# A change to a kernel

A Trainium2 kernel in raw Bass. Each change is traced through the code before it is run; then its result is given, and at the end why.

## The inputs

The reference program's inputs, by name, type and shape:

~~~text
x: float32 [8, 256, 128]
cond_8: float32 [8, 8]
L0_cond_weight: float32 [8, 128, 128]
L0_cond_mask: float32 [128, 128]
L0_cond_bias: float32 [128]
L0_ffn_gate_w: float32 [128, 8]
L0_ffn_Wg: float32 [8, 128, 352]
L0_ffn_Wu: float32 [8, 128, 352]
L0_ffn_Wd: float32 [8, 352, 128]
L0_ffn_Sg: float32 [128, 176]
L0_ffn_Su: float32 [128, 176]
L0_ffn_Sd: float32 [176, 128]
L1_cond_skill_gate: float32 [8, 128, 512]
L1_cond_skill_up: float32 [8, 128, 512]
L1_cond_skill_down: float32 [8, 512, 128]
L1_cond_shared_gate: float32 [128, 512]
L1_cond_shared_up: float32 [128, 512]
L1_cond_shared_down: float32 [512, 128]
L1_ffn_in_proj_w: float32 [384, 128]
L1_ffn_in_proj_b: float32 [384]
L1_ffn_out_proj_w: float32 [128, 128]
L1_ffn_out_proj_b: float32 [128]
L1_ffn_ln1_g: float32 [128]
L1_ffn_ln1_b: float32 [128]
L1_ffn_ln2_g: float32 [128]
L1_ffn_ln2_b: float32 [128]
L1_ffn_wg: float32 [128, 8]
L1_ffn_w1: float32 [8, 128, 512]
L1_ffn_b1: float32 [8, 512]
L1_ffn_w2: float32 [8, 512, 128]
L1_ffn_b2: float32 [8, 128]
~~~

## The kernel

This version passes the check below. Parts that the changes do not touch are left out, as marked.

~~~python
from contextlib import ExitStack
import concourse.bass as bass
from concourse import mybir
import numpy as np
ALU = mybir.AluOpType
ACT = mybir.ActivationFunctionType
AX = mybir.AxisListType
F32 = mybir.dt.float32
F32R = mybir.dt.float32r
F16 = mybir.dt.float16
BF16 = mybir.dt.bfloat16
I32 = mybir.dt.int32
U32 = mybir.dt.uint32
P = 128
B, N, D = 8, 256, 128
T = B * N
NT = T // P
E = 8
# ... lines 19 to 21 left out
SG_COLS = 2 * FA + 64 + FB
# ... lines 23 to 25 left out
H, HD = 4, 32
G, GN = 16, 16
SUB, SN = 4, 4
SUBT = 32
# ... lines 30 to 33 left out
EPS = 1e-5
TO_TILE = 1.5 * 2.0 ** 30
SKILL_SCALE = 1.0 / 12.0
BLK = 4
NB = NT // BLK
# ... lines 39 to 67 left out
def block_kernel(nc, xT_d, x_d, cond_d, condk_d, cw_d, cmask_d, cbias_d, vecs_d, const_d, gate_d, wgu_d, wd_d,
                 sgu_d, sd_d, wexp_d, wsh_d, w1_d, w2_d, b1_d, b2_d, wqkv_d, wo_d, bqkv_d, wg_d, cols1_d, out_d):
    with ExitStack() as ctx:
        def sb(name, shape, dt=F32):
            return ctx.enter_context(nc.sbuf_tensor(name, shape, dt))
        def sem(name):
            return ctx.enter_context(nc.semaphore(name))
        bank = [ctx.enter_context(nc.psum_tensor(f"bank{i}", [P, 512], F32)) for i in range(8)]
# ... lines 76 to 80 left out
        y_bc = sb("y_bc", [P, B * E])
        cw = sb("cw", [P, 2, E, P])
        condk = sb("condk", [P, 16 + SUBT])
        cbias = sb("cbias", [P, 1])
        vecs = sb("vecs", [P, 4, P])
        cbias_bc, bo_bc, g2_bc, n2_bc = (vecs[:, i, :] for i in range(4))
        const = sb("const", [P, CONST_W])
        gate_w = sb("gate_w", [P, E])
        sgu = sb("sgu", [P, SG_COLS])
        sd = sb("sd", [P, 2, D])
        wk = [sb(f"wk{k}", [P, 3 * F1]) for k in range(2)]
        wsh = sb("wsh", [P, 3 * F1])
# ... lines 93 to 98 left out
        wg = sb("wg", [P, E])
# ... lines 100 to 105 left out
        lg = sb("lg", [P, NT, E])
# ... lines 107 to 110 left out
        t8 = sb("t8", [P, NT, E])
# ... lines 112 to 137 left out
        cmask, kron = acts[:, 0], acts[:, 1]
# ... lines 139 to 152 left out
        cols1 = sb("cols1", [P, 2])
# ... lines 154 to 158 left out
        zS = h0r[:].rearrange("p t d -> p (t d)")
# ... lines 160 to 174 left out
        vv = xs
# ... lines 176 to 195 stand in the diff
        rowm = {n: sb(n + "_b", [P, P], BF16) for n in ("row_before", "row_same", "row_same_before")}
        tsum = sb("tsum", [P, E])
        tsum_b = sb("tsum_b", [P, G, E], BF16)
        exb = sb("exb", [P, G, E], BF16)
        gk = sb("gk", [P, G, E])
        sm1 = sb("sm1", [P, 6, G])
        gkT = sb("gkT", [P, P])
        base = xs
        macc = batches(acts[:, 0:2].rearrange("p a n -> p (a n)"))
        fin = batches(acts[:, 2:4].rearrange("p a n -> p (a n)"))
        nrm2 = batches(wk[0][:, 0:1024])
# ... lines 207 to 222 left out
        x1g = sb("x1g", [P, G, D])
        cblk = sb("cblk", [P, G, D])
        s_xT, s_cond, s_const, s_sh, s_exp0, s_fold, s_wsh, s_attw = (
# ... lines 226 to 232 stand in the diff
            sem(n) for n in ("cond_weights_in", "cond_mixer_ready", "cond_weights_masked", "cond_weights_product",
                             "cond_weights_by_vector", "cond_weights_by_scalar"))
        s_h0p, s_r0p, s_h0, s_h0r, s_h0st, s_lgp = (
            sem(n) for n in ("h0T_product", "h0_rows_turned", "h0T_ready",
                             "h0_rows_ready", "h0_rows_stored", "logits_product"))
        s_ssu, s_sde = sem("shared_up_copied"), sem("shared_down_copied")
        s_pool = sem("pool_chain")
        s_castb, s_taken, s_pre, s_dlt, s_edl, s_onehot, s_tab, s_slots = (
            sem(n) for n in ("constants_cast", "taken_ready", "prefix_product", "gap_ready",
                             "gap_exp", "onehots_ready", "slot_table_product", "slots_ready"))
        s_cd, s_ce, s_cr = sem("cond_gap_ready"), sem("cond_exp"), sem("cond_router_ready")
# ... lines 244 to 249 left out
        s_xg = [sem(f"xg_in{i}") for i in range(4)]
# ... lines 251 to 263 left out
        s_dhi = [sem(f"down_hi{k}") for k in range(3)]
        s_dlo = [sem(f"down_lo{k}") for k in range(2)]
        s_lo0, s_hhi, s_hlo = sem("first_lo"), sem("gemma_hid_hi"), sem("gemma_hid_lo")
        s_x1lo, s_b1w2 = sem("x1T_lo_ready"), sem("b1_w2_terms")
        s_gu1, s_gl, s_m1, s_dn, s_z = (
            sem(n) for n in ("gemma_gu", "gelu_ready", "gemma_hid", "gemma_down", "z_ready"))
        s_zs = sem("z_by_subgroup")
        s_kz0, s_bq, s_qkp, s_qk, s_kk, s_ka = (
            sem(n) for n in ("kz_zeroed", "bq_scaled", "qk_product", "q_ready", "keys_ready_vector", "keys_ready_scalar"))
        s_S, s_V, s_shift, s_vv, s_exp, s_rd, s_pn, s_pz, s_O = (
            sem(n) for n in ("scores_product", "v_product", "scores_shifted", "v_ready", "probs_exp",
# ... lines 275 to 291 stand in the diff
        shared_bank = [(0, 1, 2) if blk % 2 == 0 else (3, 6, 7) for blk in range(NB)]
        down_bank = lambda j: 0 if isinstance(j, int) and j == SLOT_TILES - 1 else 7
        block = ctx.enter_context(nc.Block())
        def store_out(engine, batches_of_groups, members, stored):
            for q in batches_of_groups:
                if q < NB - 1:
                    engine.wait_ge(s_fo, q + 1)
                for j in members:
                    g = BLK * q + j
                    if q == NB - 1:
                        engine.wait_ge(s_fov, j + 1)
# ... lines 303 to 323 stand in the diff
            sp.dma_start(b2[:], b2_d).then_inc(s_fold, 16)
            sp.dma_start(wsh[:], wsh_d).then_inc(s_wsh, 16)
            sp.dma_start(wqkv[:], wqkv_d).then_inc(s_attw, 16)
            sp.dma_start(wo[:], wo_d).then_inc(s_attw, 16)
# ... lines 328 to 333 stand in the diff
            sp.wait_ge(s_cr, 1)
# ... lines 335 to 364 left out
            with sp.Fori(0, B // 2 - 1) as bp:
                for u in range(2):
# ... lines 367 to 373 stand in the diff
            store_out(sp, range(0, NB - 2), range(BLK), s_fst)
# ... lines 375 to 378 left out
        def _(pool):
            nc.gpsimd.memset(hid[:], 0.0).then_inc(s_hpad, 1)
            pool.wait_ge(s_const, 16)
            nc.gpsimd.tensor_copy(before_b[:], K("before")).then_inc(s_castb, 1)
            nc.gpsimd.tensor_copy(ones_b[:], K("ones")).then_inc(s_castb, 1)
            nc.gpsimd.tensor_copy(ident_b[:], K("ident")).then_inc(s_castb, 1)
            nc.gpsimd.tensor_copy(mask_b[:], K("mask").unsqueeze(1).broadcast_to([P, H, P])).then_inc(s_castb, 1)
            for n in rowm:
                nc.gpsimd.tensor_copy(rowm[n][:], K(n)).then_inc(s_castb, 1)
# ... lines 388 to 394 stand in the diff
                nc.gpsimd.tensor_tensor(t, sdn[:, BLK * (blk % 2):BLK * (blk % 2) + BLK], t, ALU.add).then_inc(s_xs, 1)
            shared_rows = (slice(0, FA), slice(64, 64 + FB))
# ... lines 397 to 432 left out
            def split_lo(b, k, which, hi, lo, hi_ready, lo_ready):
                pool.wait_ge(hi_ready[k], b + 1)
                nc.gpsimd.tensor_tensor(lo[k][:], wk[k][:, which], hi[k][:].bitcast(F32), ALU.subtract).then_inc(lo_ready[k], 1)
# ... lines 436 to 439 left out
            for b in range(1, B):
                split_lo(b, 1, slice(0, 2 * F1), w_hi, w_lo, s_whi, s_wlo)
                for k in range(2):
                    split_lo(b, k, slice(2 * F1, 3 * F1), d_hi, d_lo, s_dhi, s_dlo)
                if b + 2 < B:
# ... lines 445 to 463 stand in the diff
                    link(nc.gpsimd.tensor_scalar(z, z, -0.5, 1.5, ALU.mult, ALU.add))
                    link(nc.gpsimd.tensor_tensor(w, w, z, ALU.mult))
            def rows(vec):
# ... lines 467 to 480 stand in the diff
                pool.wait_ge(s_part, E // 2 * (g + 1))
                t = part[:, g % 4 - 1:g % 4 + 1]
                link(nc.gpsimd.tensor_tensor(t[:, :, 0:2], t[:, :, 0:2], t[:, :, 2:4], ALU.add))
                nc.gpsimd.tensor_tensor(t[:, :, 0], t[:, :, 0], t[:, :, 1], ALU.add).then_inc(s_psum, 1)
                if g in (BLK + 1, 2 * BLK + 1, G - 1):
                    q = min(g // BLK - 1, NB - 2)
                    pool.wait_ge(s_seed2, q + 1)
                    scale_and_shift(q).then_inc(s_rs2, 1)
                if g % BLK == 3 and g > BLK:
                    q = g // BLK - 1
                    pool.wait_ge(s_nr2, BLK * (q + 1))
                    link(nc.gpsimd.tensor_tensor(nrg2[:, q % 2], nrm2[:, q % 2], rows(g2_bc), ALU.mult))
                    if q == 0:
                        pool.wait_ge(s_xb, 1)
                    if q >= 2:
                        pool.wait_ge(s_fst[q % 2], 16 * BLK * (q // 2))
# ... lines 497 to 505 stand in the diff
                                     bias=cbias[:]).then_inc(s_h0, 1)
# ... lines 507 to 514 left out
            act.wait_ge(s_small, 32)
# ... lines 516 to 654 left out
            act.wait_ge(s_dn, 6 * B)
# ... lines 656 to 662 stand in the diff
                act.wait_ge(s_qkp, blk + 1)
                nc.scalar.activation(qT[:, c], bank[2 * (blk % 2)][:], ACT.Identity,
                                     bias=bq_s[:], scale=HD ** -0.5).then_inc(s_qk, 1)
                act.wait_ge(s_kz0, G)
                for h in range(2):
                    a = HD * h
                    nc.scalar.activation(
                        kz[a:a + HD, BLK * blk:BLK * blk + BLK, :, h, :].rearrange("p g s k -> p (g s) k"),
                        bank[2 * (blk % 2) + 1][a:a + HD, :].rearrange("p (t k) -> p t k", k=HD),
                        ACT.Identity, bias=bqkv[a:a + HD, 1:2]).then_inc(s_ka, 1)
# ... lines 673 to 675 left out
            def exponent(blk):
                act.wait_ge(s_shift, blk + 1)
                t = pr[:, blk % 2].rearrange("p j k -> p (j k)")
                nc.scalar.activation(t, t, ACT.Exp).then_inc(s_exp, 1)
            def values_out(blk):
# ... lines 681 to 684 left out
                for s in range(SUB):
                    nc.scalar.activation(rows_of_s[:, :, s, :], bank[s][:, 0:P].rearrange("p (t n) -> p t n", n=SN), ACT.Identity,
# ... lines 687 to 700 stand in the diff
            exponent(0)
# ... lines 702 to 710 left out
            normalise1(0)
# ... lines 712 to 720 stand in the diff
            nc.scalar.activation(gkT[:], bank[3][:, 0:P], ACT.Copy).then_inc(s_gkT, 1)
            def normalise2(q):
                act.wait_ge(s_rs2, q + 1)
                if q >= 2:
# ... lines 725 to 731 stand in the diff
                                     bank[4 + blk][:].rearrange("p (g d) -> p g d", g=BLK), ACT.Copy).then_inc(s_base, 1)
            base_copy(0)
            act.wait_ge(s_gk, 1)
            for g in range(G):
                act.wait_ge(s_ym, g + 1)
                if g >= 4:
                    act.wait_ge(s_acc, g - 3)
                for e in range(E // 2):
                    nc.scalar.activation(part[:, g % 4, e], bank[2 * (g % 4) + 1][:, D * e:D * e + D], ACT.Copy,
                                         scale=gk[:, g, E // 2 + e:E // 2 + e + 1]).then_inc(s_part, 1)
# ... lines 742 to 751 left out
        def _(pe):
            ident = K("ident")
            mm = nc.tensor.matmul
# ... lines 755 to 759 left out
            def keep_warm(count, target, source):
                for _ in range(count):
                    mm(target[:], source[:, 0:P], source[:, 0:BLK * P], start=True, stop=True)
            mask_flat = mask_b[:].rearrange("p h k -> p (h k)")
            zeros = hid[:].rearrange("p a n -> p (a n)")
            def cond_weights():
                for i in range(2):
                    pe.wait_ge(s_cwm, i + 1)
                    for half in range(2):
                        for b in range(4):
                            for a in range(0, P, SUBT):
                                ins = mm(bank[6 + half][a:a + SUBT, P * b:P * b + P],
                                         kron[:, P * (2 * i + half) + SUBT * b:P * (2 * i + half) + SUBT * b + SUBT],
                                         cwm[:, i, 4 * a:4 * a + P], start=(i == 0 and b == 0), stop=(i == 1), skip_group_check=True)
                        if i == 1:
                            ins.then_inc(s_wp, 1)
            def h0_columns(blk):
                pe.wait_ge(s_wbv if blk < 2 else s_wba, blk % 2 + 1)
                for b in (2 * blk, 2 * blk + 1):
                    last = mm(bank[blk][:, N * (b % 2):N * (b % 2) + N], wbt[:, b, :], xT[:, N * b:N * b + N],
                              start=True, stop=True)
                last.then_inc(s_h0p, 1)
            def h0_of_tiles(blk):
                for i in range(BLK):
# ... lines 784 to 790 stand in the diff
            pe.wait_ge(s_xT, 16)
# ... lines 792 to 807 stand in the diff
                mm(bank[4][:, 128:256], before_b[:], taken[:].rearrange("p t e -> p (t e)"), start=True, stop=True)
                mm(bank[4][:, 256:384], ones_b[:], taken[:].rearrange("p t e -> p e t"),
# ... lines 810 to 819 left out
            def shared_down(blk):
# ... lines 821 to 826 left out
                for i in range(BLK):
                    mm(bank[5][:, P * i:P * i + P], sact[:, blk % 2, 0, P * i:P * i + P], sd[:, 0], start=True, stop=False)
                    last = mm(bank[5][:, P * i:P * i + P], sact[0:64 + FB, blk % 2, 1, P * i:P * i + P], sd[0:64 + FB, 1],
                              start=False, stop=True)
                last.then_inc(s_sdp, 1)
            def slot_table(k):
                pe.wait_ge(s_ohx, 1)
                pe.wait_ge(s_onehot, 2 * k + 3)
                for i in range(NT * k, NT * k + NT):
                    last = mm(bank[5][:, 0:SLOT_TILES], ohlo[:, :, i], ohhi[:, :, i], start=(i == 0), stop=(i == 2 * NT - 1),
# ... lines 837 to 849 stand in the diff
            slot_table(0)
            slot_table(1)
            pe.wait_ge(s_ssl, 5)
            keep_warm(1, bank[0], const)
            pe.wait_ge(s_slots, 1)
            shared_down(1)
            keep_warm(1, bank[0], const)
            shared_down(2)
            def turn_x(j, r4, ring, gathers):
                pe.wait_ge(s_xg[r4], gathers * 16)
# ... lines 860 to 938 left out
            def gemma_down(b, hh, first):
# ... lines 940 to 947 left out
                for c in range(2):
# ... lines 949 to 951 left out
                    mm(o, d_hi[k][:, a:a + P], hb_hi[:, hh % 2, n], start=(hh == 0 and c == 0), stop=False,
                       skip_group_check=True)
# ... lines 954 to 984 left out
            gemma_down(B - 1, 4, False)
# ... lines 986 to 992 stand in the diff
                    pe.wait_ge(s_qk, blk - 1)
# ... lines 994 to 996 left out
                for i in range(2):
                    last = mm(bank[2 * (blk % 2) + i][:], wqkv[:, D * i:D * i + D], zS[:, 512 * blk:512 * blk + 512],
# ... lines 999 to 1038 left out
            def project(q):
                if q < 2:
                    pe.wait_ge(s_vv, NB)
                if q >= 2:
                    pe.wait_ge(s_res, q - 1)
                for j in range(BLK):
                    mm(bank[4 + q % 2][:, P * j:P * j + P], group(zT, BLK * q + j), ident, start=(j == 0), stop=False,
                       skip_group_check=True)
                pe.wait_ge(s_ae, SUB * (q + 1))
                for j in range(BLK):
                    last = mm(bank[4 + q % 2][:, P * j:P * j + P], attT[:, q % 2, P * j:P * j + P], wo[:], start=False,
# ... lines 1050 to 1074 stand in the diff
            qkv(2)
# ... lines 1076 to 1080 left out
            project(0)
            values(1)
            project(1)
# ... lines 1084 to 1111 stand in the diff
            mm(bank[2][:, 0:P], rowm["row_same"][:], flat(exb), start=False, stop=False)
            mm(bank[2][:, 0:P], rowm["row_same_before"][:], flat(oh1b), start=False, stop=True).then_inc(s_loc, 1)
            keep_warm(3, bank[3], mask_flat)
            pe.wait_ge(s_gk, 1)
            pe.transpose(bank[3][:, 0:P], flat(gk), ident).then_inc(s_gkp, 1)
            pe.wait_ge(s_gkT, 1)
            pe.wait_ge(s_cblk, 1)
            for blk in range(NB):
                for j in range(BLK):
                    last = mm(bank[4 + blk][:, P * j:P * j + P], gkT[:], cblk[:, BLK * blk + j], start=False, stop=True,
                              skip_group_check=True)
# ... lines 1123 to 1133 left out
        def _(dve):
            v = nc.vector
            chain = [0]
            def link(ins):
                chain[0] += 1
                ins.then_inc(s_dve, 1)
                dve.wait_ge(s_dve, chain[0])
            def row(ap, n):
                return ap.unsqueeze(1).broadcast_to([P, n, ap.shape[-1]])
            def col(ap, n=E):
                return ap.unsqueeze(2).broadcast_to([P, ap.shape[-1], n])
            def first_max(vals, n, top, index, onehot, tmp, steps=K("iota")[:, 0:E]):
                link(v.tensor_reduce(top, vals, AX.X, ALU.max))
                link(v.tensor_tensor(tmp, vals, col(top), ALU.is_lt))
                link(v.scalar_tensor_tensor(out=tmp, in0=tmp, scalar=float(E), in1=row(steps, n),
                                            op0=ALU.mult, op1=ALU.add))
                link(v.tensor_reduce(index, tmp, AX.X, ALU.min))
                link(v.tensor_tensor(onehot, row(steps, n), col(index), ALU.is_equal))
# ... lines 1152 to 1191 stand in the diff
            for i in range(2):
                v.tensor_copy(wbt[:, 2 * i:2 * i + 2].rearrange("p b d -> p (b d)"), bank[6][:, N * i:N * i + N]).then_inc(s_wbv, 1)
            dve.wait_ge(s_small, 32)
            for blk in (1, 3):
                dve.wait_ge(s_h0p, blk + 1)
# ... lines 1197 to 1203 stand in the diff
            dve.wait_ge(s_lgp, NB + 1)
# ... lines 1205 to 1207 left out
            first_max(logit, NT, mtop[0][:], itop[0][:], oh[0][:], t8[:], steps)
            link(v.scalar_tensor_tensor(out=logit, in0=oh[0][:], scalar=-BIG, in1=logit, op0=ALU.mult, op1=ALU.add))
            first_max(logit, NT, mtop[1][:], itop[1][:], oh[1][:], t8[:], steps)
            v.tensor_tensor(taken[:], oh[0][:], oh[1][:], ALU.add).then_inc(s_taken, 1)
            v.tensor_tensor(dlt[:], mtop[1][:], mtop[0][:], ALU.subtract).then_inc(s_dlt, 1)
# ... lines 1213 to 1300 left out
            def b1_by_w2(e, c):
# ... lines 1302 to 1304 left out
                if c == 0:
                    ins = v.tensor_scalar(out, w2_rows, b1_col, None, ALU.mult)
                else:
# ... lines 1308 to 1314 stand in the diff
                xgT_copy(j + 1, (j + 1) % 2, j >= 1)
# ... lines 1316 to 1319 left out
            for j in range(4, 6):
# ... lines 1321 to 1326 stand in the diff
                    xgT_copy(j + 1, (u + 1) % 2, True)
# ... lines 1328 to 1336 left out
            def x1_row(b, par, stored):
# ... lines 1338 to 1345 left out
                for i in range(2):
                    t = b * 2 + i
                    dve.wait_ge(s_half, b * 2 + i + 1)
                    ins = v.scalar_tensor_tensor(out=x1t[:, par, i], in0=yg[:, par, i, 1], scalar=stored["p"](1, t),
# ... lines 1350 to 1378 left out
            def gemma_hid(b, hh, ring):
# ... lines 1380 to 1385 left out
                if k < 2:
                    w = cwt[:, k, b:b + 1] if isinstance(b, int) else cwt[:, k, bass.ds(b, 1)]
                    ins = v.scalar_tensor_tensor(out=hid_bank[hh % 2][:], in0=gl[:, hh % 2], scalar=w,
                                                 in1=bank[2 + hh % 2][:], op0=ALU.mult, op1=ALU.mult)
                else:
                    ins = v.tensor_tensor(hid_bank[hh % 2][:], gl[:, hh % 2], bank[2 + hh % 2][:], ALU.mult)
# ... lines 1392 to 1413 left out
            dve.sem_inc(s_x1, 1)
            x1_lo(0, 0)
            for k, raw in enumerate((*wk, wsh)):
                dve.wait_ge(s_dhi[k], 1)
                v.tensor_tensor(d_lo[k][:], raw[:, 2 * F1:], d_hi[k][:].bitcast(F32), ALU.subtract).then_inc(s_lo0, 1)
# ... lines 1419 to 1422 left out
                dve_row(bp * 2 + 1, 1, bp * 64 + 64, bp * 2 + 1)
# ... lines 1424 to 1430 stand in the diff
                dve.wait_ge(s_kz0, G)
# ... lines 1432 to 1438 left out
            def shift_scores(blk):
# ... lines 1440 to 1444 left out
                v.tensor_tensor(pr[:, blk % 2], scored, col(smax[:, blk % 2], HD), ALU.subtract).then_inc(s_shift, 1)
            def denominators(blk):
                dve.wait_ge(s_exp, blk + 1)
                link(v.tensor_reduce(den[:, blk % 2], pr[:, blk % 2], AX.X, ALU.add))
                v.reciprocal(rden[:, blk % 2], den[:, blk % 2]).then_inc(s_rd, 1)
            def turn_probs(blk):
                dve.wait_ge(s_pn, blk + 1)
                if blk >= 2:
                    dve.wait_ge(s_O, blk - 1)
# ... lines 1454 to 1474 stand in the diff
            keys_out(2)
# ... lines 1476 to 1486 left out
            residual(0)
# ... lines 1488 to 1501 stand in the diff
            by_e = oh1[:].rearrange("p g e -> p e g")
# ... lines 1503 to 1505 left out
            link(v.tensor_tensor(exb[:].rearrange("p g e -> p e g"), incl[:], tot[:], ALU.subtract))
            link(v.tensor_copy(tsum_b[:], row(incl[:, :, G - 1], G)))
            dve.sem_inc(s_oh1, 1)
# ... lines 1509 to 1518 left out
            for p in range(G // 2):
# ... lines 1520 to 1524 left out
                for e in range(E // 2):
                    for g in (2 * p, 2 * p + 1):
# ... lines 1527 to 1529 left out
                        ins = v.scalar_tensor_tensor(
# ... lines 1531 to 1533 left out
                        ins.then_inc(s_dve, 1)
                dve.wait_ge(s_psum, p + 1)
                for g in (2 * p, 2 * p + 1):
                    dve.wait_ge(s_dve, chain[0] - 1 + g % 2)
                    acc = macc[:, q % 2, g % BLK]
                    v.tensor_tensor(acc, acc, part[:, g % 4, 0], ALU.add).then_inc(s_acc, 1)
# ... lines 1540 to 1550 stand in the diff
                v.tensor_tensor(nrg2[:, q % 2, j], nrm2[:, q % 2, j], g2_bc, ALU.mult).then_inc(s_dve, 1)
                chain[0] += 1
            for j in range(BLK):
                dve.wait_ge(s_dve, chain[0] - BLK + 1 + j)
                v.tensor_tensor(fin[:, q % 2, j], nrg2[:, q % 2, j], x1g[:, BLK * q + j], ALU.add).then_inc(s_fov, 1)
def kernel(**a):
# ... lines 1557 to 1573 left out
    ins = {
# ... lines 1575 to 1614 left out
~~~

## The check

Each version is built for the chip and then run in the instruction-level simulator with its race detector on. The run must end, and the outputs must be finite and agree with the reference within bounds. A version can fail by a data race, a semaphore race, a deadlock, NaN or inf, wrong values, a read of memory that it has not written, or a refusal by the build. The simulator fills memory that was never written with NaN and refuses most reads of bytes that still belong to an earlier tile. The race detector takes semaphore waits and drains, with what follows from them, as order. Queue order serves between TensorE's matmuls and transposes, except in the row-tile case below; on another engine it does not order a compute instruction's write after an earlier compute instruction's read, whatever the distance. It also counts as data races, when nothing orders them, two engines on one PSUM bank and 32-partition quadrant, reads included; two matmuls from different row tiles of one tiling mode into one bank and quadrant; and two Pool instructions in which different Q7 cores both read or both write the same 16 partitions, the cores being counted from each operand's start partition. A wait on an engine's compute instruction covers its earlier compute instructions. Most reads of SBUF or PSUM bytes last written under another tensor's name are refused, padding included.

## Change 1, to the kernel above

~~~diff
--- before.py
+++ after.py
@@ -176,20 +176,23 @@
         def batches(buffer):
             return buffer.rearrange("p (a j d) -> p a j d", a=2, j=BLK)
         attT = wk[1][:, 0:1024].rearrange("p (a n) -> p a n", a=2)
-        res = batches(wsh[:, 0:1024])
+        def four_batches(buffer):
+            return buffer.rearrange("p (a j d) -> p a j d", a=NB, j=BLK)
+        res = four_batches(zS)
         prod_flat = prod[:].rearrange("p a e d -> p (a e d)")
-        nrm = batches(prod_flat[:, 0:1024])
+        nrm = four_batches(prod_flat)
         part = prod_flat.rearrange("p (a e d) -> p a e d", a=4, e=E // 2)
-        st1 = sb("st1", [P, 2, BLK, 6])
-        mv1 = sb("mv1", [P, 2, BLK, 2])
-        var_e = sb("var_e", [P, 2, BLK])
-        rs1 = sb("rs1", [P, 2, BLK])
-        newton = sb("newton", [P, 2, BLK])
-        half_var = sb("half_var", [P, 2, BLK])
+        st1 = sb("st1", [P, NB, BLK, 6])
+        mv1 = sb("mv1", [P, NB, BLK, 2])
+        var_e = sb("var_e", [P, NB, BLK])
+        rs1 = sb("rs1", [P, NB, BLK])
+        newton = sb("newton", [P, NB, BLK])
+        half_var = sb("half_var", [P, NB, BLK])
         warm = sb("warm", [P, 1])
-        shift1 = sb("shift1", [P, 2, BLK])
+        shift1 = sb("shift1", [P, NB, BLK])
         y1T = cw[:, :, :, :].rearrange("p a e d -> p (a e) d")
-        lg1 = lg
+        logits1 = bank[2][:, 0:G * E].rearrange("p (g e) -> p g e", g=G)
+        turn_bank = [bank[i] for i in (6, 7, 0, 1)]
         e1 = lgb
         oh1 = oh[0]
         oh1b = sb("oh1b", [P, G, E], BF16)
@@ -226,7 +229,7 @@
             sem(n) for n in ("xT_in", "cond_in", "const_in", "shared_in", "experts_in",
                              "fold_in", "gemma_shared_in", "attention_in"))
         s_dve = sem("dve_chain")
-        s_condk, s_small = sem("cond_values_in"), sem("small_in")
+        s_condk, s_small, s_sgu = sem("cond_values_in"), sem("small_in"), sem("shared_gate_up_in")
         s_h0v, s_sactv = sem("h0T_ready_vector"), sem("shared_act_vector")
         s_ohx = sem("tile_onehots_by_token")
         s_cw, s_kron, s_cwm, s_wp, s_wbv, s_wba = (
@@ -275,17 +278,17 @@
                              "rden_ready", "probs_scaled", "probs_turned", "o_product"))
         s_ae, s_Y, s_res, s_YT, s_yT = (
             sem(n) for n in ("attT_ready", "proj_product", "residual_ready", "y1_turned", "y1T_ready"))
-        s_seed, s_rs1, s_nr1, s_nr1v, s_xb, s_acc, s_seed2, s_rs2, s_nr2, s_fov = (
-            sem(n) for n in ("norm1_seed", "norm1_scale_ready", "norm1_scaled", "norm1_last_scaled",
+        s_seed, s_rs1, s_nr1, s_nr1v, s_yTv, s_xb, s_acc, s_seed2, s_rs2, s_nr2, s_fov = (
+            sem(n) for n in ("norm1_seed", "norm1_scale_ready", "norm1_scaled", "norm1_last_scaled", "y1T_last_ready",
                              "x1_plus_bias", "moe_accumulated", "norm2_seed", "norm2_scale_ready",
                              "norm2_scaled", "last_final_ready"))
         s_l1, s_gap1, s_e1, s_oh1, s_loc, s_gk, s_gkp, s_gkT, s_bp, s_base = (
             sem(n) for n in ("moe_logits", "moe_gap", "moe_exp", "moe_onehot", "moe_location",
                              "moe_gates", "gates_turned", "gatesT_ready", "bias_product",
                              "base_ready"))
-        s_x1g, s_cblk, s_ym, s_fo, s_lgc, s_part, s_psum = (
+        s_x1g, s_cblk, s_ym, s_fo, s_part, s_psum = (
             sem(n) for n in ("x1_grouped_in", "cblk_ready", "moe_product", "final_ready",
-                             "moe_logits_copied", "moe_parts_ready", "moe_parts_summed"))
+                             "moe_parts_ready", "moe_parts_summed"))
         s_fsta = sem("out_stored_by_scalar")
         s_fst = [sem(f"out_stored{i}") for i in range(2)]
         group = lambda ap, g: ap[:, P * g:P * g + P]
@@ -303,21 +306,25 @@
                     engine.dma_start(out_d[:, GN * g:GN * g + GN, :], fin[:, q % 2, j, :]).then_inc(stored[q % 2], 16)
         @block.sync
         def _(sp):
+            sp.dma_start(condk[:], condk_d).then_inc(s_condk, 16)
             sp.dma_start(cw[:, 0].rearrange("p e d -> p (e d)"), cw_d).then_inc(s_cw, 16)
-            sp.dma_start(cmask, cmask_d.unsqueeze(0).broadcast_to([P // SUBT, SUBT, 512])).then_inc(s_cw, 16)
+            for i in range(4):
+                sp.dma_start(cmask[SUBT * i:SUBT * i + SUBT], cmask_d).then_inc(s_cw, 16)
             sp.dma_start(xT[:], xT_d).then_inc(s_xT, 16)
+            sp.dma_start(cbias[:], cbias_d).then_inc(s_small, 16)
+            sp.dma_start(gate_w[:], gate_d).then_inc(s_small, 16)
             sp.dma_start(const[:], const_d).then_inc(s_const, 16)
-            sp.dma_start(y_bc[:], cond_d.rearrange("b e -> (b e)").partition_broadcast(P)).then_inc(s_cond, 16)
-            sp.dma_start(vecs[:], vecs_d.partition_broadcast(P)).then_inc(s_cond, 16)
-            sp.dma_start(sgu[:], sgu_d).then_inc(s_sh, 16)
+            sp.dma_start(sgu[:], sgu_d).then_inc(s_sgu, 16)
             sp.dma_start(sd[:], sd_d).then_inc(s_sh, 16)
             sp.dma_start(xs[:], x_d.rearrange("(t p) d -> p t d", p=P)).then_inc(s_sh, 16)
+            sp.dma_start(y_bc[:], cond_d.rearrange("b e -> (b e)").partition_broadcast(P)).then_inc(s_cond, 16)
             sp.dma_start(wgu[:], wgu_d).then_inc(s_exp0, 16)
             sp.dma_start(wd[:], wd_d).then_inc(s_exp0, 16)
             for blk in range(NB):
                 sp.wait_ge(s_h0r, blk + 1)
                 sp.dma_start(h0_rows[512 * blk:512 * blk + 512, :].rearrange("(t p) d -> p t d", p=P),
                              h0r[:, BLK * blk:BLK * blk + BLK, :]).then_inc(s_h0st, 16)
+            sp.wait_ge(s_xg[1], 16)
             sp.dma_start(w12in[:, 0], w1_d).then_inc(s_fold, 16)
             sp.dma_start(w12in[:, 1], w2_d).then_inc(s_fold, 16)
             sp.dma_start(b1[:], b1_d).then_inc(s_fold, 16)
@@ -328,6 +335,7 @@
             sp.dma_start(bqkv[:], bqkv_d).then_inc(s_attw, 16)
             sp.dma_start(wg[:], wg_d).then_inc(s_attw, 16)
             sp.dma_start(cols1[:], cols1_d).then_inc(s_attw, 16)
+            sp.dma_start(vecs[:], vecs_d.partition_broadcast(P)).then_inc(s_attw, 16)
             gate_up_part, down_part = slice(0, 2 * F1), slice(2 * F1, 3 * F1)
             def load_skill(e, k, part, loaded):
                 sp.dma_start(wk[k][:, part], wexp_d[bass.ds(e, 1), :, part].rearrange("a p n -> (a p) n")).then_inc(loaded, 16)
@@ -367,7 +375,7 @@
                     row_traffic(bp * 2 + u + 1, (u + 1) % 2)
             row_traffic(B - 1, 1)
             sp.wait_ge(s_x1st, 16 * B)
-            sp.wait_ge(s_dn, 6 * B)
+            sp.wait_ge(s_gu1, 6 * B - 2)
             for l in range(B):
                 sp.dma_start(x1g[GN * l:GN * l + GN, :, :],
                              x1_rows[N * l:N * l + N, :].rearrange("(g n) d -> n g d", n=GN)).then_inc(s_x1g, 16)
@@ -388,7 +396,7 @@
             for k in range(2):
                 nc.gpsimd.tensor_copy(step_h[k], K("iota")[:, 64 * k:64 * k + 64].unsqueeze(2).broadcast_to([P, 64, 2 * NT])).then_inc(s_castb, 1)
             nc.gpsimd.tensor_copy(token_h[:], K("token").unsqueeze(1).broadcast_to([P, 2, NT])).then_inc(s_castb, 1)
-            pool.wait_ge(s_sh, 48)
+            pool.wait_ge(s_sh, 32)
             def shared_xs(blk):
                 pool.wait_ge(s_sde, blk + 1)
                 t = xs[:, BLK * blk:BLK * blk + BLK]
@@ -445,19 +453,20 @@
                     gather_results(b + 2)
                 for g in range((b - 1) * G // (B - 1), b * G // (B - 1)):
                     nc.gpsimd.memset(kz[:, g], 0.0).then_inc(s_kz0, 1)
+            pool.wait_ge(s_x1g, 16 * B)
+            pool.wait_ge(s_attw, 96)
+            nc.gpsimd.tensor_tensor(x1g[:], x1g[:], n2_bc.unsqueeze(1).broadcast_to([P, G, D]), ALU.add).then_inc(s_xb, 1)
             pool.wait_ge(s_cge, 1)
-            pool.wait_ge(s_dn, 6 * B)
+            pool.wait_ge(s_gu1, 6 * B)
             nc.gpsimd.tensor_tensor(cblk[:], c_ge[:].unsqueeze(1).broadcast_to([P, G, D]),
                                     K("own_group").unsqueeze(2).broadcast_to([P, G, D]), ALU.mult).then_inc(s_cblk, 1)
-            pool.wait_ge(s_x1g, 16 * B)
-            nc.gpsimd.tensor_tensor(x1g[:], x1g[:], n2_bc.unsqueeze(1).broadcast_to([P, G, D]), ALU.add).then_inc(s_xb, 1)
             chain = [0]
             def link(ins):
                 chain[0] += 1
                 ins.then_inc(s_pool, 1)
                 pool.wait_ge(s_pool, chain[0])
             def newton_steps(q):
-                w, z, v = rs1[:, q % 2], newton[:, q % 2], var_e[:, q % 2]
+                w, z, v = rs1[:, q], newton[:, q], var_e[:, q]
                 for _ in range(3):
                     link(nc.gpsimd.tensor_tensor(z, w, w, ALU.mult))
                     link(nc.gpsimd.tensor_tensor(z, z, v, ALU.mult))
@@ -467,14 +476,14 @@
                 return vec.unsqueeze(1).broadcast_to([P, BLK, D])
             def scale_and_shift(q):
                 newton_steps(q)
-                link(nc.gpsimd.tensor_tensor(shift1[:, q % 2], mv1[:, q % 2, :, 0], rs1[:, q % 2], ALU.mult))
-                return nc.gpsimd.tensor_scalar(shift1[:, q % 2], shift1[:, q % 2], -1.0, None, ALU.mult)
+                link(nc.gpsimd.tensor_tensor(shift1[:, q], mv1[:, q, :, 0], rs1[:, q], ALU.mult))
+                return nc.gpsimd.tensor_scalar(shift1[:, q], shift1[:, q], -1.0, None, ALU.mult)
             for blk in range(NB):
                 pool.wait_ge(s_rd, blk + 1)
                 t = pr[:, blk % 2]
                 nc.gpsimd.tensor_tensor(t, t, rden[:, blk % 2].unsqueeze(2).broadcast_to([P, BLK * H, HD]),
                                         ALU.mult).then_inc(s_pn, 1)
-            for q in range(NB - 1):
+            for q in range(NB // 2):
                 pool.wait_ge(s_seed, q + 1)
                 scale_and_shift(q).then_inc(s_rs1, 1)
             for g in range(1, G, 2):
@@ -497,9 +506,6 @@
                     nc.gpsimd.tensor_tensor(fin[:, q % 2], nrg2[:, q % 2], x1g[:, BLK * q:BLK * q + BLK], ALU.add).then_inc(s_fo, 1)
         @block.scalar
         def _(act):
-            act.dma_start(condk[:], condk_d).then_inc(s_condk, 16)
-            act.dma_start(cbias[:], cbias_d).then_inc(s_small, 16)
-            act.dma_start(gate_w[:], gate_d).then_inc(s_small, 16)
             def h0T_out(blk):
                 act.wait_ge(s_h0p, blk + 1)
                 nc.scalar.activation(h0T[:, 512 * blk:512 * blk + 512], bank[blk][:], ACT.Identity,
@@ -656,7 +662,7 @@
             nc.scalar.activation(subgroup_columns(B - 1), bank[4][:, 0:N].rearrange("p (t n) -> p t n", n=SN),
                                  ACT.Copy).then_inc(s_zs, 1)
             z_copy(B - 1)
-            act.wait_ge(s_attw, 80)
+            act.wait_ge(s_attw, 96)
             act.wait_ge(s_bq, 1)
             def qkv_out(blk):
                 c = slice(512 * blk, 512 * blk + 512)
@@ -687,14 +693,12 @@
                                          bias=bqkv[:, 2:3]).then_inc(s_ae, 1)
             def normalise1(q):
                 act.wait_ge(s_rs1, q + 1)
-                if q >= 2:
-                    act.wait_ge(s_YT, q - 1)
                 for j in range(BLK):
-                    nc.scalar.activation(nrm[:, q % 2, j], res[:, q % 2, j], ACT.Identity,
-                                         bias=shift1[:, q % 2, j:j + 1], scale=rs1[:, q % 2, j:j + 1]).then_inc(s_nr1, 1)
+                    nc.scalar.activation(nrm[:, q, j], res[:, q, j], ACT.Identity,
+                                         bias=shift1[:, q, j:j + 1], scale=rs1[:, q, j:j + 1]).then_inc(s_nr1, 1)
             def y1T_out(q):
                 act.wait_ge(s_YT, q + 1)
-                nc.scalar.activation(y1T[:, BLK * q:BLK * q + BLK], bank[6 + q % 2][:].rearrange("p (g k) -> p g k", g=BLK),
+                nc.scalar.activation(y1T[:, BLK * q:BLK * q + BLK], turn_bank[q][:].rearrange("p (g k) -> p g k", g=BLK),
                                      ACT.Identity, bias=cols1[:, 1:2], scale=cols1[:, 0:1]).then_inc(s_yT, 1)
             qkv_out(0)
             qkv_out(1)
@@ -712,9 +716,7 @@
             y1T_out(0)
             normalise1(1)
             y1T_out(1)
-            normalise1(2)
             y1T_out(2)
-            y1T_out(3)
             act.wait_ge(s_gap1, 1)
             nc.scalar.activation(e1[:], t8[:], ACT.Exp).then_inc(s_e1, 1)
             act.wait_ge(s_gkp, 1)
@@ -725,7 +727,7 @@
                     act.wait_ge(s_fo, q - 1)
                 for j in range(BLK):
                     nc.scalar.activation(nrm2[:, q % 2, j], macc[:, q % 2, j], ACT.Identity,
-                                         bias=shift1[:, q % 2, j:j + 1], scale=rs1[:, q % 2, j:j + 1]).then_inc(s_nr2, 1)
+                                         bias=shift1[:, q, j:j + 1], scale=rs1[:, q, j:j + 1]).then_inc(s_nr2, 1)
             def base_copy(blk):
                 act.wait_ge(s_bp, blk + 1)
                 nc.scalar.activation(base[:, BLK * blk:BLK * blk + BLK],
@@ -784,7 +786,7 @@
                     last = pe.transpose(row_bank[blk][:, P * i:P * i + P], group(h0T, BLK * blk + i), ident)
                 last.then_inc(s_r0p, 1)
             pe.wait_ge(s_hpad, 1)
-            keep_warm(3, bank[5], zeros)
+            keep_warm(4, bank[5], zeros)
             pe.wait_ge(s_kron, 1)
             cond_weights()
             keep_warm(1, bank[5], zeros)
@@ -792,16 +794,20 @@
             h0_columns(0)
             h0_columns(1)
             pe.wait_ge(s_small, 32)
+            h0_columns(2)
             logits(0)
-            h0_columns(2)
+            h0_columns(3)
             logits(1)
-            h0_columns(3)
+            keep_warm(1, bank[5], zeros)
             logits(2)
             logits(3)
             pe.wait_ge(s_const, 16)
             mm(bank[4][:, 480:480 + E], ident, K("iota")[:, 0:E], start=True, stop=True).then_inc(s_lgp, 1)
-            for blk in range(NB):
-                h0_of_tiles(blk)
+            h0_of_tiles(0)
+            h0_of_tiles(1)
+            keep_warm(1, bank[5], zeros)
+            h0_of_tiles(2)
+            h0_of_tiles(3)
             def prefixes():
                 pe.wait_ge(s_castb, 4 + len(rowm))
                 pe.wait_ge(s_taken, 1)
@@ -837,13 +843,14 @@
                               skip_group_check=True)
                 if k == 1:
                     last.then_inc(s_tab, 1)
-            pe.wait_ge(s_sh, 48)
+            pe.wait_ge(s_sgu, 16)
             pe.wait_ge(s_h0r, 1)
             shared_gu(0)
             prefixes()
             pe.wait_ge(s_h0r, NB)
             shared_gu(1)
             shared_gu(2)
+            pe.wait_ge(s_sh, 32)
             shared_down(0)
             shared_gu(3)
             pe.wait_ge(s_sde, 1)
@@ -986,7 +993,7 @@
             keep_warm(5, bank[6], mask_flat)
             gemma_down(B - 1, 5, False)
             keep_warm(3, bank[6], mask_flat)
-            pe.wait_ge(s_attw, 80)
+            pe.wait_ge(s_attw, 96)
             pe.wait_ge(s_zs, B)
             def qkv(blk):
                 if blk >= 2:
@@ -1050,25 +1057,28 @@
                               stop=True, skip_group_check=True)
                 last.then_inc(s_Y, 1)
             def turn_y(q):
-                if q < NB - 1:
+                if q < 2:
                     pe.wait_ge(s_nr1, BLK * (q + 1))
+                    pe.wait_ge(s_shift, q + 3)
                 else:
-                    keep_warm(8, bank[2], mask_flat)
-                    pe.wait_ge(s_nr1v, 1)
-                if q < 2:
-                    pe.wait_ge(s_shift, q + 3)
-                if q >= 2:
-                    pe.wait_ge(s_lgc, q - 1)
+                    pe.wait_ge(s_nr1v, q - 1)
                 for j in range(BLK):
-                    last = pe.transpose(bank[6 + q % 2][:, P * j:P * j + P], nrm[:, q % 2, j], ident)
+                    last = pe.transpose(turn_bank[q][:, P * j:P * j + P], nrm[:, q, j], ident)
                 last.then_inc(s_YT, 1)
             def router(q):
-                if q == NB - 1:
-                    keep_warm(3, bank[2], mask_flat)
-                pe.wait_ge(s_yT, q + 1)
+                if q < NB - 1:
+                    pe.wait_ge(s_yT, q + 1)
+                else:
+                    pe.wait_ge(s_yTv, 1)
                 for g in range(BLK * q, BLK * q + BLK):
-                    last = mm(bank[6 + q % 2][:, E * (g % BLK):E * (g % BLK) + E], y1T[:, g], wg[:], start=True, stop=True)
+                    last = mm(logits1[:, g], y1T[:, g], wg[:], start=True, stop=True)
                 last.then_inc(s_l1, 1)
+            def base_rows(q):
+                if q < 2:
+                    pe.wait_ge(s_res, q + 3)
+                for j in range(BLK):
+                    mm(bank[4 + q][:, P * j:P * j + P], y1T[:, BLK * q + j], ident, start=(j == 0), stop=False,
+                       skip_group_check=True)
             qkv(0)
             qkv(1)
             scores(0)
@@ -1084,28 +1094,27 @@
             values(2)
             project(2)
             values(3)
+            project(3)
+            keep_warm(2, bank[3], mask_flat)
             turn_y(0)
-            project(3)
+            keep_warm(2, bank[3], mask_flat)
             router(0)
+            base_rows(0)
             turn_y(1)
+            keep_warm(2, bank[3], mask_flat)
             router(1)
             turn_y(2)
+            turn_y(3)
             router(2)
-            turn_y(3)
+            keep_warm(1, bank[3], mask_flat)
             router(3)
             def moe_product(g):
                 for i in range(2):
                     last = mm(bank[2 * (g % 4) + i][:], y1T[:, g], W12[:, 512 * i:512 * i + 512], start=True, stop=True)
                 last.then_inc(s_ym, 1)
             moe_product(0)
-            for g in range(G):
-                if g == 0:
-                    pe.wait_ge(s_res, NB)
-                    pe.wait_ge(s_lgc, NB - 1)
-                if g == G - BLK:
-                    pe.wait_ge(s_lgc, NB)
-                mm(bank[4 + g // BLK][:, P * (g % BLK):P * (g % BLK) + P], y1T[:, g], ident, start=(g % BLK == 0), stop=False,
-                   skip_group_check=True)
+            for q in range(1, NB):
+                base_rows(q)
             pe.wait_ge(s_oh1, 1)
             flat = lambda t: t[:].rearrange("p g e -> p (g e)")
             mm(bank[2][:, 0:P], rowm["row_before"][:], flat(tsum_b), start=True, stop=False)
@@ -1152,40 +1161,41 @@
             def row_stats(src, q):
                 for j in range(BLK):
                     chain[0] += 1
-                    v.bn_stats(st1[:, q % 2, j], src[:, q % 2, j]).then_inc(s_dve, 1)
+                    v.bn_stats(st1[:, q, j], src[:, j]).then_inc(s_dve, 1)
                 return chain[0]
             def row_moments(q, stats):
                 dve.wait_ge(s_dve, stats)
                 for j in range(BLK):
-                    ins = v.bn_aggr(mv1[:, q % 2, j], st1[:, q % 2, j])
-                link(ins)
+                    ins = v.bn_aggr(mv1[:, q, j], st1[:, q, j])
                 chain[0] += 1
-                v.tensor_scalar(var_e[:, q % 2], mv1[:, q % 2, :, 1], EPS, None, ALU.add).then_inc(s_dve, 1)
+                ins.then_inc(s_dve, 1)
                 return chain[0]
-            def first_guess(q, variances):
-                dve.wait_ge(s_dve, variances)
-                w = rs1[:, q % 2]
-                link(v.tensor_scalar(w.bitcast(I32), var_e[:, q % 2].bitcast(I32), 1, None, ALU.logical_shift_right))
+            def first_guess(qs, aggregated):
+                dve.wait_ge(s_dve, aggregated)
+                w = rs1[:, qs]
+                link(v.tensor_scalar(var_e[:, qs], mv1[:, qs, :, 1], EPS, None, ALU.add))
+                link(v.tensor_scalar(w.bitcast(I32), var_e[:, qs].bitcast(I32), 1, None, ALU.logical_shift_right))
                 return v.tensor_scalar(w.bitcast(I32), w.bitcast(I32), -1.0, float(0x5f3759df), ALU.mult, ALU.add)
             def moments(src, q):
-                return first_guess(q, row_moments(q, row_stats(src, q)))
-            def last_normalise(src, out, q):
-                w, z, h = rs1[:, q % 2], newton[:, q % 2], half_var[:, q % 2]
-                link(v.tensor_scalar(h, var_e[:, q % 2], -0.5, None, ALU.mult))
+                return first_guess(slice(q, q + 1), row_moments(q, row_stats(src, q)))
+            def scales(qs):
+                w, z, h = rs1[:, qs], newton[:, qs], half_var[:, qs]
+                link(v.tensor_scalar(h, var_e[:, qs], -0.5, None, ALU.mult))
                 for _ in range(3):
                     link(v.tensor_tensor(z, w, w, ALU.mult))
                     link(v.tensor_tensor(z, z, h, ALU.mult))
                     link(v.scalar_tensor_tensor(out=w, in0=z, scalar=1.5, in1=w, op0=ALU.add, op1=ALU.mult))
+            def normalise(src, out, q):
                 for j in range(BLK):
-                    ins = v.tensor_scalar(out[:, q % 2, j], src[:, q % 2, j], mv1[:, q % 2, j, 0:1],
-                                          rs1[:, q % 2, j:j + 1], ALU.subtract, ALU.mult)
+                    ins = v.tensor_scalar(out[:, j], src[:, j], mv1[:, q, j, 0:1], rs1[:, q, j:j + 1],
+                                          ALU.subtract, ALU.mult)
                 return ins
             dve.wait_ge(s_condk, 16)
             v.tensor_tensor(kron.rearrange("p (c b t) -> p c b t", c=4, b=4),
                             condk[:, 0:16].rearrange("p (c b) -> p c b", c=4).unsqueeze(3).broadcast_to([P, 4, 4, SUBT]),
                             condk[:, 16:].unsqueeze(1).unsqueeze(1).broadcast_to([P, 4, 4, SUBT]), ALU.mult).then_inc(s_kron, 1)
             raw = cw[:, 0].rearrange("p e d -> p (e d)").rearrange("p (a n) -> p a n", a=2)
-            dve.wait_ge(s_cw, 32)
+            dve.wait_ge(s_cw, 80)
             for i in range(2):
                 v.tensor_tensor(cwm[:, i], raw[:, i], cmask[:], ALU.mult).then_inc(s_cwm, 1)
             dve.wait_ge(s_wp, 1)
@@ -1197,7 +1207,7 @@
                 v.tensor_scalar(h0T[:, 512 * blk:512 * blk + 512], bank[blk][:], cbias[:, 0:1], None, ALU.add).then_inc(s_h0v, 1)
             v.memset(sact[0:64, :, 1], 0.0).then_inc(s_dve, 1)
             chain[0] += 1
-            dve.wait_ge(s_cond, 32)
+            dve.wait_ge(s_cond, 16)
             yv = y_bc[:].rearrange("p (b e) -> p b e", b=B)
             link(v.tensor_reduce(cs[:, 0], yv, AX.X, ALU.max))
             v.tensor_tensor(cd[:], yv, col(cs[:, 0]), ALU.subtract).then_inc(s_cd, 1)
@@ -1308,7 +1318,6 @@
                     dve.wait_ge(s_b1w2, e * C2 + c)
                     ins = v.scalar_tensor_tensor(out=out, in0=w2_rows, scalar=b1_col, in1=out, op0=ALU.mult, op1=ALU.add)
                 ins.then_inc(s_b1w2, 1)
-            dve.wait_ge(s_fold, 64)
             dve.wait_ge(s_hpad, 1)
             xgT_copy(0, 0, False)
             for j in range(4):
@@ -1321,6 +1330,7 @@
                 xgT_copy(j + 1, (j + 1) % 2, True)
                 hidden(j, j % 2, True)
                 y_copy(j - 2, j - 2, None)
+            dve.wait_ge(s_fold, 64)
             with dve.Fori(1, ROUNDS - 1) as jj:
                 for u in range(4):
                     j = jj * 4 + (u + 2)
@@ -1424,7 +1434,7 @@
             dve_row(B - 2, 0, 64 * (B // 2), B - 2)
             dve_row(B - 1, 1, None, None, last=True)
             hid_lo(B - 1, 5, True)
-            dve.wait_ge(s_attw, 80)
+            dve.wait_ge(s_attw, 96)
             v.tensor_scalar(bq_s[:], bqkv[:, 0:1], HD ** -0.5, None, ALU.mult).then_inc(s_bq, 1)
             def keys_out(blk):
                 dve.wait_ge(s_qkp, blk + 1)
@@ -1454,21 +1464,16 @@
                 v.transpose(turned[:, blk % 2], pr[:, blk % 2]).then_inc(s_pz, 1)
             def residual(q):
                 dve.wait_ge(s_Y, q + 1)
-                if q >= 2:
-                    dve.wait_ge(s_nr1, BLK * (q - 1))
-                link(v.tensor_tensor(res[:, q % 2], bank[4 + q % 2][:].rearrange("p (g d) -> p g d", g=BLK),
-                                     row(bo_bc, BLK), ALU.add))
-                dve.sem_inc(s_res, 1)
-                if q < NB - 1:
-                    moments(res, q).then_inc(s_seed, 1)
+                v.tensor_tensor(res[:, q], bank[4 + q % 2][:].rearrange("p (g d) -> p g d", g=BLK),
+                                row(bo_bc, BLK), ALU.add).then_inc(s_res, 1)
+                dve.wait_ge(s_res, q + 1)
+                if q < 2:
+                    moments(res[:, q], q).then_inc(s_seed, 1)
                 else:
-                    link(moments(res, q))
-                    dve.wait_ge(s_YT, NB - 2)
-                    last_normalise(res, nrm, q).then_inc(s_nr1v, 1)
-            def logits_out(q):
-                dve.wait_ge(s_l1, q + 1)
-                v.tensor_copy(lg1[:, BLK * q:BLK * q + BLK], bank[6 + q % 2][:, 0:BLK * E].rearrange(
-                    "p (g e) -> p g e", g=BLK)).then_inc(s_lgc, 1)
+                    aggregated = row_moments(q, row_stats(res[:, q], q))
+                    if q == NB - 1:
+                        link(first_guess(slice(2, NB), aggregated))
+                        scales(slice(2, NB))
             keys_out(0)
             keys_out(1)
             shift_scores(0)
@@ -1488,14 +1493,15 @@
             turn_probs(3)
             residual(1)
             residual(2)
-            logits_out(0)
             residual(3)
-            logits_out(1)
-            logits_out(2)
-            logits_out(3)
-            dve.wait_ge(s_lgc, NB)
-            link(v.tensor_reduce(sm1[:, 0], lg1[:], AX.X, ALU.max))
-            v.tensor_tensor(t8[:], lg1[:], col(sm1[:, 0]), ALU.subtract).then_inc(s_gap1, 1)
+            for q in (2, 3):
+                normalise(res[:, q], nrm[:, q], q).then_inc(s_nr1v, 1)
+            dve.wait_ge(s_YT, NB)
+            v.tensor_scalar(y1T[:, 3 * BLK:], turn_bank[3][:].rearrange("p (g k) -> p g k", g=BLK), cols1[:, 0:1], cols1[:, 1:2],
+                            ALU.mult, ALU.add).then_inc(s_yTv, 1)
+            dve.wait_ge(s_l1, NB)
+            link(v.tensor_reduce(sm1[:, 0], logits1, AX.X, ALU.max))
+            v.tensor_tensor(t8[:], logits1, col(sm1[:, 0]), ALU.subtract).then_inc(s_gap1, 1)
             dve.wait_ge(s_e1, 1)
             first_max(e1[:], G, sm1[:, 1], sm1[:, 2], oh1[:], Q[:])
             link(v.tensor_copy(oh1b[:], oh1[:]))
@@ -1540,11 +1546,12 @@
                 if p % 2:
                     dve.wait_ge(s_acc, 2 * p + 2)
                     if q < NB - 1:
-                        moments(macc, q).then_inc(s_seed2, 1)
-            link(moments(macc, NB - 1))
+                        moments(macc[:, q % 2], q).then_inc(s_seed2, 1)
             q = NB - 1
+            link(moments(macc[:, q % 2], q))
+            scales(slice(q, q + 1))
             dve.wait_ge(s_fo, q - 1)
-            link(last_normalise(macc, nrm2, q))
+            link(normalise(macc[:, q % 2], nrm2[:, q % 2], q))
             dve.wait_ge(s_fst[q % 2], 16 * BLK * (q // 2))
             dve.wait_ge(s_xb, 1)
             for j in range(BLK):
~~~

### Trace

Step 1. Hunks in order.
- Buffers: `res` becomes four batches on `zS` (h0r); `nrm` four batches on prod; `st1`, `mv1`, `var_e`, `rs1`, `newton`, `half_var`, `shift1` get NB rows. `logits1` is in bank 2; `turn_bank` is 6, 7, 0, 1.
- Semaphores: `s_sgu` and `s_yTv` added, `s_lgc` removed.
- SP: condk, cbias and gate_w move here; cmask as four DMAs; y_bc later; vecs on `s_attw`; new wait `s_xg[1]` 16; x1g wait becomes `s_gu1` 6B-2.
- Pool: `s_sh` 32; x1g add before cblk; rows indexed by q; norm1 only for q 0, 1.
- Act: no `s_YT` wait in normalise1; `s_attw` 96; normalise1(2) and y1T_out(3) dropped.
- PE: h0_columns and logits reordered, more keep_warm, split sgu/sd waits, turn_y/router/base_rows reordered.
- DVE: `s_cw` 80, `s_cond` 16, later `s_fold` wait, new norm helpers, residual, y1T tail and logits read.

Step 2. Load counts. `s_cw`: cw 16 plus 4 x 16 = 80, matching `dve.wait_ge(s_cw, 80)`; the four slices fill partitions 0-127. `s_small`: cbias and gate_w give 32. `s_sh`: sd and xs give 32, awaited by Pool and by PE before shared_down(0); sgu has `pe.wait_ge(s_sgu, 16)`. `s_cond`: y_bc only, 16. `s_attw`: wqkv, wo, bqkv, wg, cols1, vecs = 96, and every printed waiter says 96. Full counts are awaited, as the Trainium skill's DMA page requires.

Step 3. vecs now arrives late. Its printed readers are residual (`bo_bc`) after DVE's `s_attw` 96, the Pool x1g add (`n2_bc`) after its own 96, and `g2_bc`, later on both engines. No use of `cbias_bc` is printed; h0 rows are transposes of an h0T that already carries the bias.

Step 4. Can `sp.wait_ge(s_xg[1], 16)` block forever? SP has by then issued xT, const, sgu, sd, xs, `wgu` and `wd`, and all h0 row stores, which the first gathers need. What it holds back includes s_fold, s_wsh, s_attw and the skill weights. DVE's `s_fold` 64 used to precede the xgT copies; now it follows j = 0..5. The lines at old 1328-1336 are left out, so b1_by_w2's calls are not printed; the shown j = 4, 5 trip has none. The j = 5 gather adds to the same semaphore beyond 16, and a ring slot is reused only after its turn, so the value 16 comes from the first gather.

Step 5. Early PE order. h0_columns(2) and (3) write banks 2 and 3 earlier and need only `s_wba` 1, 2 from Act; logits need h0T. Nothing cycles. The extra keep_warm in bank 5 between h0_of_tiles(1) and (2): could row_bank hold bank 5? Its definition is left out. The waits indicate otherwise: h0r 1 precedes shared_gu(0) on banks 0, 1, 2, and h0r NB precedes shared_gu(1) on 3, 6, 7. Bank 5's next printed use is shared_down or slot_table. `zeros` is hid, awaited by `s_hpad`.

Step 6. Dropping `s_dn` leaves x1g's loads behind `s_gu1` 6B-2 and the cblk write behind `s_gu1` 6B. x1_rows is guarded by `s_x1st` 16B. Pool reaches the x1g wait after its last split_lo, so the gu products do not depend on what follows. `s_gu1` reaches 6 per b, as `s_dn` does.

Step 7. res on zS. Batch q overwrites columns 512q..512q+511, read by qkv(q). project(0) is issued after all qkv (qkv(3) must be in the unprinted lines before it, since no later line has one) and after `s_vv` NB. Matmuls finish in program order, so `s_Y` 1 shows zS drained. project reads zT, not zS. All four writes wait on `s_Y`.

Step 8. nrm on prod shares bytes with `part`. Act writes part for g = 0 after `s_ym` 1; moe_product(0) follows turn_y(3) on PE, so all transposes of nrm are done. Act's q 0, 1 and DVE's q 2, 3 have disjoint 512-column batches, hence the removed `s_YT` waits guarded a reuse that is gone. prod is one tensor, so no foreign name arises.

Step 9. Banks. turn_y(0), (1) use 6, 7 behind `s_shift` 3, 4. project(3) waits `s_ae` 16, so values_out has left banks 0-3 before keep_warm on 3, router on 2, and turns on 0, 1. moe_product(0) writes 0 and 1: router(2) waited `s_yT` 3 (Act read bank 0) and router(3) waited `s_yTv` 1 (DVE read bank 1). base_rows(0) writes bank 4 after `s_res` 3, residual(2) being its last reader; base_rows(1) writes bank 5 after `s_res` 4; (2), (3) take 6, 7, whose readers were covered by yT 1, 2. Bank 4 stays an open group with no other start before the gates product.

Step 10. logits1 in bank 2 holds 16 x 8 = 128 columns. Each router matmul starts and stops on its own columns; `first_mm` clears bits, not data, as the Trainium skill's PSUM page states. DVE reads after `s_l1` 4; PE's next bank 2 write follows `s_oh1`, which comes after t8 on DVE. Both DVE reads have one PSUM input.

Step 11. Progress. Act: normalise1(0), y1T_out(0), normalise1(1), y1T_out(1), y1T_out(2), e1. PE: turn 0, router 0 (yT 1), base 0 (res 3), turn 1 (nr1 8), router 1, turn 2 (nr1v 1), turn 3 (nr1v 2), router 2 (yT 3), router 3 (yTv 1). DVE: residuals 0-3, normalise 2, 3, `s_YT` 4, yTv, `s_l1` 4. project(3) needs res 2, which is reachable, and Pool seeds 0, 1 come before. No cycle.

Step 12. DVE chain. row_stats adds 4 incremented bn_stats; row_moments adds one on the last bn_aggr and returns that count; first_guess waits it, links twice, and returns an uncounted instruction, which callers link or give `s_seed`/`s_seed2`. For slice(2, 4), the count from q = 3 covers q = 2. scales links every step, so normalise reads finished rs1. y1T's tail uses scale cols1[0], bias cols1[1], mult then add, equal to Act's affine; both pointers are fp32.

Step 13. rs1, mv1, shift1 rows are reused by norm2. DVE's seed2 work follows `s_l1` 4, hence yT 2, hence both normalise1 calls and Pool's rs1 work. Norm2 rows never repeat. Space grows by about 416 bytes; the total cannot be formed.

Step 14. Nothing printed fails. The riskiest access is moe_product(0) overwriting banks 0 and 1 just after Act and DVE read the turns; router(2)'s `s_yT` 3 and router(3)'s `pe.wait_ge(s_yTv, 1)` close it. Residual doubt lies in row_bank and the unprinted s_fold users. The forecast is a pass.

Verdict before the run: it passes the check (chance of passing: 80 in 100).

### Result

The version passed the check. It also gave the right result on a Trainium2 chip.

## Why change 1 passed

A near version failed with a semaphore race:

~~~text
SemaphoreRace: DVE (I-5694) waits for semaphore $115 cond_weights_in >= 32, which can be met by SP (I-53) (incremented it to 16), SP (I-54) (incremented it to 32) and also by SP (I-56) (incremented it to 64), SP (I-57) (incremented it to 80): on hardware the wait may pass after either.
~~~

From that version to this one:

~~~diff
--- before.py
+++ after.py
@@ -1196,5 +1196,5 @@
                             condk[:, 16:].unsqueeze(1).unsqueeze(1).broadcast_to([P, 4, 4, SUBT]), ALU.mult).then_inc(s_kron, 1)
             raw = cw[:, 0].rearrange("p e d -> p (e d)").rearrange("p (a n) -> p a n", a=2)
-            dve.wait_ge(s_cw, 32)
+            dve.wait_ge(s_cw, 80)
             for i in range(2):
                 v.tensor_tensor(cwm[:, i], raw[:, i], cmask[:], ALU.mult).then_inc(s_cwm, 1)
~~~

The easiest place to break was the mask load. The old code filled `cmask` with one broadcast DMA, so `s_cw` ended at 32. The change issues four DMAs, `cmask[SUBT * i:SUBT * i + SUBT]`, each adding 16, so with the `cw` load the total is 80. `dve.wait_ge(s_cw, 80)` equals that total, so only all five completions can meet it, and `cwm` then reads a whole `raw` and `cmask`.

The near version kept 32. Its message says SP I-53 and I-54 can meet that value, and also I-56 and I-57. I-53 is likely the `cw` load and the others slices of the mask; the message does not name buffers. The rule comes from the message: a wait must not be one that different increments can meet, unless those it does not count are ordered after the wait or after the ones it counts. The Trainium skill's DMA page gives the hardware reason: DMAs finish independently, and with several on one semaphore a partial count does not tell which bytes have landed. On a chip, a passed 32 could leave mask slices, or part of `cw`, unread from memory (not run). The passing kernel before the change had two DMAs and a total of 32, so its 32 was the full count.

The trace in hindsight. The forecast was right. Step 2 decided it: it added 16 and 4 x 16 to 80 and matched the wait. Step 13's 416 bytes recounts: 192 for `st1`, 64 for `mv1`, and 32 for each of the five others. Steps 4, 5, 6 and 7 leaned on left-out lines: the `b1_by_w2` calls, `row_bank`, the `s_gu1` increments and the values code. The pass settles these doubts for the simulator's checks, and the chip run gave the right result, though one right run does not prove every order there.

To carry over. When one DMA is split into several on the same semaphore, recount every increment and check that each wait on it equals the new full total, or that the increments beyond its value are ordered after the wait or after those it counts, since a smaller value can otherwise be met by different DMAs.
